# A change to a kernel

A Trainium2 kernel in raw Bass. Each change is traced through the code before it is run; then its result is given, and at the end why.

## The inputs

The reference program's inputs, by name, type and shape:

~~~text
L0_attn_x: float32 [2, 1024, 512]
L0_attn_Wq: float32 [512, 512]
L0_attn_bq: float32 [512]
L0_attn_Wk: float32 [512, 512]
L0_attn_bk: float32 [512]
L0_attn_Wv: float32 [512, 512]
L0_attn_bv: float32 [512]
L0_attn_Wo: float32 [512, 512]
L0_attn_bo: float32 [512]
L0_ffn_gate_w: float32 [1408, 512]
L0_ffn_up_w: float32 [1408, 512]
L0_ffn_down_w: float32 [512, 1408]
L0_ffn_gate_s: float32 [1408]
L0_ffn_up_s: float32 [1408]
L0_ffn_down_s: float32 [512]
~~~

## The kernel

This version passes the check below. Parts that the changes do not touch are left out, as marked.

~~~python
from contextlib import ExitStack
import concourse.bass as bass
from concourse import mybir
ALU = mybir.AluOpType
ACT = mybir.ActivationFunctionType
AX_X = mybir.AxisListType.X
F32 = mybir.dt.float32
F32R = mybir.dt.float32r
F16 = mybir.dt.float16
BF16 = mybir.dt.bfloat16
I32 = mybir.dt.int32
P = 128
NB, S, H = 2, 1024, 512
NH, D = 16, 32
INTER = 1408
KC = H // P
IT = INTER // P
CH = 512
CC = S // CH
TJ = CH // P
KT = S // P
HEADS = NB * NH
HALF = P // (D // 2)
VW = 3 * D + 1
VP = VW + 1
SCALE = float(1.0 / (D ** 0.5))
LN_EPS = 1e-5
NEG = -1e30
SHIFT = 55.0
SLOTS = 4
K_DOT = 3 * D
K_ALL = K_DOT + 3
S_PIECES = []
# ... lines 34 to 41 left out
M_ENTRY = 5
M_AFTER = 4
S_BANKS = [[piece] for piece in S_PIECES[:-2]] + [S_PIECES[-2:]]
S_BANKS.insert(M_ENTRY, [])
ST_PIECES = [(0, 0, 512, 0), (0, 512, 512, 512), (1, 128, 384, 128), (1, 512, 512, 512),
             (2, 256, 384, 256), (2, 640, 384, 640), (3, 384, 384, 384), (3, 768, 256, 768),
             (6, 768, 256, 768), (4, 512, 512, 512), (7, 768, 256, 896), (5, 640, 384, 640)]
KT_ORDER = list(dict.fromkeys(p[0] for p in ST_PIECES))
NPC = len(ST_PIECES)
NS = NPC - 1
assert len(S_BANKS) == NPC
def s_before(entry):
    return entry - (entry > M_ENTRY)
LAST_PIECE = [max(i for i, p in enumerate(ST_PIECES) if p[0] == kt) for kt in range(KT)]
P_OFF = [sum(S - P * k for k in range(kt)) for kt in range(KT + 1)]
PV_TERMS = [(kt, qt, part) for kt in KT_ORDER for qt in range(kt, KT) for part in range(2)]
PV_TERMS.sort(key=lambda term: (KT_ORDER.index(term[0]) // 2, term[1] >= KT // 2))
LAST_KEYS = [[kt for kt in KT_ORDER if kt <= qt][-1] for qt in range(KT)]
PV_LAST_FIRST = [term for term in PV_TERMS if term[1] < KT // 2][-1]
PV_COUNTS = [0, 5, 9, 9, 8, 10, 8, 8, 8, 2, 0, 5]
assert len(PV_COUNTS) == NPC and sum(PV_COUNTS) == len(PV_TERMS)
DVE_HIGH = [kt for kt in KT_ORDER if kt in (5, 7)]
POOL_LOW = [kt for kt in KT_ORDER if kt in (0, 1, 2, 3, 4, 6)]
DVE_LOW = [kt for kt in KT_ORDER if kt not in POOL_LOW]
assert not set(DVE_HIGH) & set(POOL_LOW)
FFN_COLS = KC * INTER
W_PIECE = 2 * H
FLAG_W = 768
FLAG_N = 3 * FFN_COLS // FLAG_W
FLAG_CH = -(-FLAG_N // (NB * CC))
FLAG_LAST = FLAG_N - (NB * CC - 1) * FLAG_CH
FLAG_BESIDE = range(FLAG_LAST - 1, FLAG_LAST)
assert FLAG_N * FLAG_W == 3 * FFN_COLS and FLAG_LAST >= 3
FFN_PIECE = 3 * FFN_COLS // HEADS
assert IT * H == FFN_COLS
def transformer_block(nc, x, wq, wk, wv, wo, bqk, bv, bo, ffn, gs, us, ds, cos, sin, shift_rows, out):
    ctx = ExitStack()
    with ctx:
        def sb(name, shape, dt, scope=ctx):
            return scope.enter_context(nc.sbuf_tensor(name, shape, dt))
        def sem(name):
            return ctx.enter_context(nc.semaphore(name))
        scratch = nc.dram_tensor("qk_scratch", [2, 4, HEADS, D // 2, S], F32, kind="Internal").ap()
        shift_copy = nc.dram_tensor("shift_copy", [1 + K_ALL - K_DOT, SLOTS * S], F32, kind="Internal").ap()
        ffn_copy = nc.dram_tensor("ffn_copy", [P, 3 * FFN_COLS], F32, kind="Internal").ap()
        with ExitStack() as under_xT:
            masked = sb("masked", [P, 2, 512], BF16, under_xT)
        xT_hi = sb("xT_hi", [P, KC, CH], F32R)
        xT_lo = sb("xT_lo", [P, KC, CH], F32R)
# ... lines 91 to 118 left out
        tok = sb("tok", [P, KT, NB, H], F32)
# ... lines 120 to 160 left out
            y_sb = sb("y_sb", [P, TJ, H], F32, stage_c2)
        ps = ctx.enter_context(nc.psum_tensor("ps", [P, 8, 512], F32))
        T_BANK, MM_BANK = 0, 4
        S_BANK, ST_BANK, O_BANK = 0, 3, 6
        RING = 3
        M_BANK = S_BANK + M_ENTRY % RING
# ... lines 167 to 185 left out
        t_hi = sem("t_hi")
        t_lo = sem("t_lo")
# ... lines 188 to 207 left out
        s_max = sem("s_max")
# ... lines 209 to 211 left out
        max_T = sem("max_T")
        max_in = [sem(f"max_in{k}") for k in range(SLOTS)]
        st_ps = sem("st_ps")
        exp_done = sem("exp_done")
# ... lines 216 to 222 left out
        o_done = sem("o_done")
# ... lines 224 to 231 left out
        xr_ready = sem("xr_ready")
        o_ps = sem("o_ps")
        x2_ready = sem("x2_ready")
        flag_ready = sem("flag_ready")
        g_ps = sem("g_ps")
        u_ps = sem("u_ps")
        silu_ready = sem("silu_ready")
        hid_ready = sem("hid_ready")
        hid_hi_done = sem("hid_hi_done")
        hid_lo_done = sem("hid_lo_done")
        down_ps = sem("down_ps")
        y_scaled = sem("y_scaled")
        y_ready = sem("y_ready")
        y_out = [sem(f"y_out{j}") for j in range(TJ)]
        N_CH = NB * CC
        block = ctx.enter_context(nc.Block())
        def stage_a_done(eng):
            eng.wait_ge(v32_ready, N_CH * TJ)
            eng.wait_ge(v2_ready, N_CH * TJ)
            eng.wait_ge(v3_ready, N_CH * TJ)
            eng.wait_ge(v_ps, N_CH * TJ)
            for k in range(2):
                eng.wait_ge(scr_out[k], 32 * 2 * N_CH)
        def stage_b_done(eng):
            eng.wait_ge(pv_done, HEADS)
            eng.wait_ge(o_done, HEADS)
            eng.wait_ge(st_ps, NPC * HEADS)
            eng.wait_ge(s_max, NS * HEADS)
            eng.wait_ge(max_T, HEADS)
        def stage_c1_done(eng):
            eng.wait_ge(x2_ready, N_CH * TJ)
        def chunks(eng):
            with eng.Fori(0, NB) as b:
                for cc in range(CC):
                    yield b, cc, b * CC + cc
        def t_bank(j, c2=False):
            return T_BANK + ((j + 2) % TJ if c2 else j)
        @block.sync
        def _(sp):
            def load_x(dst, c):
                b, cc = divmod(c, CC)
                return sp.dma_start(dst, x[b, cc * CH:(cc + 1) * CH, :].rearrange("(j p) h -> p j h", p=P))
# ... lines 274 to 290 left out
            def load_flag_piece(c, k):
                sp.wait_ge(flag_done, FLAG_CH * c + max(k - 1, 0))
                sp.dma_start(w_st[:, k % 2, 0:FLAG_W], ffn[:, bass.ds((FLAG_CH * c + k) * FLAG_W, FLAG_W)]).then_inc(w_in[k % 2], 16)
            def load_head(t, slot):
                q, k = scratch[0], scratch[1]
                at = bass.ds(t, 1)
                hi, both = slice(0, 2), slice(0, 4)
                for dst, rows, src, parts in ((q_st, slice(0, 32), q, hi), (q_st, slice(32, 96), q, both),
                                              (k_st, slice(0, 64), k, both), (k_st, slice(64, 96), k, hi)):
                    sp.dma_start(dst[rows, slot, :].bitcast(F32), src[parts, at, :, :].rearrange("r o i s -> r (o i) s")).then_inc(head_in[slot], 16)
            sp.dma_start(shift_copy, shift_rows).then_inc(shift_copied, 16)
            sp.wait_ge(w_lo_done, 6)
            for c in range(N_CH):
# ... lines 304 to 309 left out
                for p in range(4):
                    if c == N_CH - 1 and p == 2:
                        sp.wait_ge(qk_ps, 4 * N_CH)
                        for k in range(2):
                            sp.wait_ge(scr_out[k], 32 * 2 * CC)
                        sp.wait_ge(shift_copied, 16)
                        sp.dma_start(q_st[K_DOT + 2:K_ALL, :, :].rearrange("p t s -> p (t s)").bitcast(F32), shift_copy[0:1, :]).then_inc(q_rows, 16)
# ... lines 317 to 319 left out
                    for half, done, st in ((0, rot_hi, st_hi), (1, rot_lo, st_lo)):
                        sp.wait_ge(done, 4 * c + p + 1)
                        dst = scratch[p // 2, 2 * half:2 * half + 2, b * NH + p % 2 * HALF:b * NH + (p % 2 + 1) * HALF, :, cc * CH:(cc + 1) * CH]
                        sp.dma_start(dst.rearrange("e h i s -> (h i) e s"), st[:, p % 2, :, :].bitcast(F32)).then_inc(scr_out[p % 2], 16)
# ... lines 324 to 328 left out
            def load_max(u, slot):
                sp.wait_ge(max_T, u + 1)
                for part in range(2):
                    sp.dma_start(q_st[K_DOT + part:K_DOT + part + 1, slot, :].bitcast(F32), neg_max_T[part * KT:(part + 1) * KT, slot % 2, :]).then_inc(max_in[slot], 16)
            def b_step(t, j, last=False):
                if not (last and j >= SLOTS - 1):
                    load_max(t + 1, (j + 1) % SLOTS)
                cols = bass.ds(t * FFN_PIECE, FFN_PIECE)
                sp.dma_start(ffn_copy[:, cols], ffn[:, cols]).then_inc(ffn_copied, 16)
                if not last:
                    sp.wait_ge(st_ps, NPC * (t + 1))
                    load_head(t + SLOTS, j)
            stage_a_done(sp)
# ... lines 342 to 353 left out
            sp.dma_start(bo_sb[:, :], bo.partition_broadcast(P)).then_inc(c_in, 16)
            sp.dma_start(ds_sb[:, :], ds.partition_broadcast(P)).then_inc(c_in, 16)
            load_x(xr[:, 0, :, :], 0).then_inc(xr_in[0], 16)
            load_x(xr[:, 1, :, :], 1).then_inc(xr_in[1], 16)
            sp.wait_ge(ffn_copied, 16 * HEADS)
            for m, (dst, done) in enumerate(((wg_sb, gate_in), (wu_sb, up_in), (wd_sb, down_in))):
                sp.dma_start(dst[:, :, :].rearrange("p a n -> p (a n)").bitcast(F32), ffn_copy[:, m * FFN_COLS:(m + 1) * FFN_COLS]).then_inc(done, 16)
                if m < CC:
                    sp.wait_ge(x2_ready, TJ * (m + 1))
                    load_x(xr[:, m, :, :], CC + m).then_inc(xr_in[CC + m], 16)
            for b, cc, c in chunks(sp):
                for j in range(TJ):
                    sp.wait_ge(y_ready, TJ * c + j + 1)
                    sp.dma_start(out[bass.ds(b, 1), cc * CH + j * P:cc * CH + (j + 1) * P, :].rearrange("o p h -> (o p) h"), y_sb[:, j, :]).then_inc(y_out[j], 16)
            for j in range(TJ):
                sp.wait_ge(y_out[j], 16 * N_CH)
        @block.gpsimd
        def _(pool):
            pool.memset(ident[:, :], 0.0)
            pool.memset(ident_b[:, :], 0.0)
            pool.memset(mask_kq[:, :], 0.0)
            pool.memset(mask_qk[:, :], 0.0)
            pool.memset(eps[:, :], LN_EPS)
            pool.memset(v_sb[:, :, :, 3 * D:VP], 1.0).then_inc(consts, 1)
            pool.wait_ge(consts, 1)
# ... lines 379 to 394 left out
                def rest(j):
                    pool.wait_ge(v1_ready, TJ * c + j + 1)
                    pool.wait_ge(v2_ready, TJ * c + max(j - 1, 0))
                    pool.wait_ge(v3_ready, TJ * c + max(j - 1, 0))
                    v1 = v_sb[:, cc * TJ + j, bass.ds(b * NH, NH), 0:D]
                    pool.tensor_tensor(v_rest[:, j % 2, :].rearrange("p (h d) -> p h d", d=D),
                                       v32[:, j, :].rearrange("p (h d) -> p h d", d=D), v1, ALU.subtract).then_inc(rest_ready, 1)
                def third(j):
                    pool.wait_ge(v2_ready, TJ * c + j + 1)
                    v2 = v_sb[:, cc * TJ + j, bass.ds(b * NH, NH), D:2 * D]
                    v3 = v_sb[:, cc * TJ + j, bass.ds(b * NH, NH), 2 * D:3 * D]
                    pool.tensor_tensor(v3, v_rest[:, j % 2, :].rearrange("p (h d) -> p h d", d=D), v2, ALU.subtract).then_inc(v3_ready, 1)
# ... lines 407 to 415 left out
            def b_step(t, j):
                for kt in POOL_LOW:
                    pool.wait_ge(exp_done, NPC * t + LAST_PIECE[kt] + 1)
                    cols = slice(P_OFF[kt], P_OFF[kt + 1])
                    pool.tensor_tensor(p_lo[:, j % 2, cols], p32[:, cols], p_hi[:, j % 2, cols], ALU.subtract).then_inc(p_lo_pool, 1)
            with pool.Fori(0, HEADS // SLOTS) as it:
                for j in range(SLOTS):
# ... lines 423 to 425 left out
            for c in range(N_CH):
                pool.wait_ge(xr_in[c], 16)
                for j in range(TJ):
                    xt = xr[:, c % CC, j, :]
                    pool.tensor_tensor(xt, xt, bo_sb[:, :], ALU.add).then_inc(xr_ready, 1)
                if c == 0:
                    pool.wait_ge(flag_done, FLAG_N + 1)
                    pool.partition_all_reduce(flag_all[:, :], flag_part[:, :], P, bass.bass_isa.ReduceOp.max).then_inc(flag_ready, 1)
                    pool.wait_ge(flag_ready, 1)
                    pool.tensor_copy(flag_int[:, :], flag_all[:, :]).then_inc(flag_ready, 1)
            stage_c1_done(pool)
            for b, cc, c in chunks(pool):
                for i in range(IT):
                    pool.wait_ge(hid_hi_done, IT * c + i + 1)
                    pool.wait_ge(down_ps, IT * c + max(i - 2, 0))
                    pool.tensor_tensor(hid_lo[:, i % 3, :], hid[:, i % 2, :], hid_hi[:, i % 3, :].bitcast(F32), ALU.subtract).then_inc(hid_lo_done, 1)
                for j in range(TJ):
                    pool.wait_ge(y_scaled, TJ * c + j + 1)
                    pool.tensor_tensor(y_sb[:, j, :], y_sb[:, j, :], tok[:, cc * TJ + j, bass.ds(b, 1), :].rearrange("p o h -> p (o h)"), ALU.add).then_inc(y_ready, 1)
        @block.scalar
        def _(act):
            def std_of(n):
                act.wait_ge(ln_moments, n + 1)
                act.activation(std[:, :], moments[:, :, 1], ACT.Sqrt, bias=eps[:, 0:1]).then_inc(ln_std, 1)
            def transposed_hi(n, j, c2=False):
                act.wait_ge(t_ps, TJ * n + j + 1)
                act.copy(xT_hi[:, :, j * P:(j + 1) * P], ps[:, t_bank(j, c2), :].rearrange("p (k t) -> p k t", t=P)).then_inc(t_hi, 1)
            act.wait_ge(consts, 2)
            act.activation(std[:, 0:1], eps[:, 0:1], ACT.Sqrt).then_inc(sqrt_loaded, 1)
            act.wait_ge(sqrt_loaded, 1)
            std_of(0)
            def weight_hi(n):
                m, cols = n // 2, slice(n % 2 * 2, n % 2 * 2 + 2)
                act.wait_ge(w_in[n % 2], 16 * (n // 2 + 1))
                act.copy(w_hi[m][:, cols, :].rearrange("p a n -> p (a n)"), w_st[:, n % 2, :]).then_inc(w_hi_done, 1)
            weight_hi(0)
            transposed_hi(0, 0)
# ... lines 463 to 470 left out
            for c in range(N_CH):
                b, cc = divmod(c, CC)
                def evacuate(p):
                    n = 4 * c + p
                    act.wait_ge(qk_ps, n + 1)
                    if n >= 2:
                        act.wait_ge(rope_done, n - 1)
                    bank = MM_BANK + 2 * (p % 2)
                    act.activation(even[:, p % 2, :], ps[:, bank, :], ACT.Identity, bias=bqk_sb[:, 2 * p:2 * p + 1])
                    act.activation(odd[:, p % 2, :], ps[:, bank + 1, :], ACT.Identity, bias=bqk_sb[:, 2 * p + 1:2 * p + 2]).then_inc(eo_ready, 1)
                def high(p):
                    n = 4 * c + p
                    act.wait_ge(rope_done, n + 1)
                    if n >= 2:
                        act.wait_ge(scr_out[p % 2], 32 * (n // 2))
                    act.copy(st_hi[:, p % 2, :, :].rearrange("p e s -> p (e s)"),
                             rot[:, p % 2, :, :].rearrange("p e s -> p (e s)")).then_inc(rot_hi, 1)
# ... lines 488 to 500 left out
                if c == N_CH - 1:
                    high(3)
                def v_part(j, part, src, ready, done):
                    act.wait_ge(ready, TJ * c + j + 1)
                    act.copy(v_sb[:, cc * TJ + j, b * NH:(b + 1) * NH, part * D:(part + 1) * D],
                             src[:, j if part == 0 else j % 2, :].rearrange("p (h d) -> p h d", d=D)).then_inc(done, 1)
                def next_tile(j):
                    if c + 1 < N_CH:
                        act.wait_ge(v_ps, TJ * c + j + 1)
                        transposed_hi(c + 1, j)
# ... lines 511 to 524 left out
            def exp_piece(t, j, i):
                kt, q0, w, keep = ST_PIECES[i]
                act.wait_ge(st_ps, NPC * t + i + 1)
                at = P_OFF[kt] + keep - P * kt
                scores = ps[:, ST_BANK + i % RING, keep - q0:w]
                ins = act.activation(p32[:, at:at + q0 + w - keep], scores, ACT.Exp, scale=SCALE)
                if kt not in DVE_HIGH:
                    ins = act.activation(p_hi[:, j % 2, at:at + q0 + w - keep], scores, ACT.Exp, scale=SCALE)
                ins.then_inc(exp_done, 1)
            def b_step(t, j, it, first=False, last=False):
                def next_max():
                    act.wait_ge(max_T_ps, t + 2)
                    if not (first and j < 1):
                        act.wait_ge(max_in[(j - 1) % SLOTS], 32 * (it + (j - 1) // SLOTS + 1))
                    act.copy(neg_max_T[:, (j + 1) % 2, :], ps[0:2 * KT, M_BANK, 0:P]).then_inc(max_T, 1)
                def exps(kt):
                    if not (first and j == 0):
                        if kt in POOL_LOW:
                            act.wait_ge(p_lo_pool, len(POOL_LOW) * (t - 1) + POOL_LOW.index(kt) + 1)
                        else:
                            act.wait_ge(p_lo_dve, len(DVE_LOW) * (t - 1) + DVE_LOW.index(kt) + 1)
                    for i in range(NPC):
                        if ST_PIECES[i][0] == kt:
                            exp_piece(t, j, i)
                            if i == M_AFTER and not (last and j == SLOTS - 1):
                                next_max()
                if not (first and j < 2):
                    act.wait_ge(pv_done, t - 1)
                for kt in KT_ORDER:
                    exps(kt)
# ... lines 555 to 557 left out
            act.wait_ge(max_T_ps, 1)
            act.copy(neg_max_T[:, 0, :], ps[0:2 * KT, M_BANK, 0:P]).then_inc(max_T, 1)
            act.wait_ge(rope_done, 4 * N_CH)
            act.wait_ge(wo_in, 16)
            act.copy(wo_hi[:, :, :], wo_st[:, :, :]).then_inc(wo_hi_done, 1)
            stage_a_done(act)
            for j in range(SLOTS):
                b_step(j, j, 0, first=True)
            with act.Fori(1, HEADS // SLOTS - 1) as it:
                for j in range(SLOTS):
                    b_step(it * SLOTS + j, j, it)
            for j in range(SLOTS):
                b_step(HEADS - SLOTS + j, j, HEADS // SLOTS - 1, last=True)
            stage_b_done(act)
            def copy_tiles(c):
                b, cc = divmod(c, CC)
                act.wait_ge(ln_done, N_CH + c + 1)
                act.wait_ge(t_ps, TJ * (2 * N_CH + c))
                for j in range(TJ):
                    act.copy(xst_c[:, j, :], xh[:, cc * TJ + j, b, :]).then_inc(x2_tokens, 1)
            for j in range(TJ):
                transposed_hi(N_CH, j)
            for c in range(N_CH):
                if c + 1 < N_CH:
                    for j in range(TJ):
                        act.wait_ge(o_ps, TJ * c + j + 1)
                        transposed_hi(N_CH + c + 1, j)
                else:
                    for j in range(TJ):
                        act.wait_ge(o_ps, TJ * c + j + 1)
                        transposed_hi(2 * N_CH, j, c2=True)
                if c == N_CH - 2:
                    copy_tiles(0)
                std_of(N_CH + c)
            stage_c1_done(act)
            for c in range(N_CH):
                for i in range(IT):
# ... lines 595 to 597 left out
                    act.wait_ge(g_ps, n + 1)
                    act.wait_ge(hid_ready, IT * c + max(i - 1, 0))
                    act.activation(silu[:, i % 2, :], ps[:, T_BANK + 2 * (i % 2), :], ACT.Silu, scale=gs_sb[:, i:i + 1]).then_inc(silu_ready, 1)
                    act.wait_ge(hid_ready, n + 1)
                    act.wait_ge(down_ps, IT * c + max(i - 2, 0))
                    act.copy(hid_hi[:, i % 3, :], hid[:, i % 2, :]).then_inc(hid_hi_done, 1)
                if c + 1 < N_CH:
# ... lines 605 to 607 left out
        def _(dve):
            def ln_first(n, tiles):
                for j in range(TJ):
                    ins = dve.bn_stats(stats[:, j, :], tiles[j])
                ins.then_inc(ln_stats, 1)
                ln_moments_of(n)
            def ln_moments_of(n):
                dve.wait_ge(ln_stats, n + 1)
                for j in range(TJ):
                    ins = dve.bn_aggr(moments[:, j, :], stats[:, j, :])
                ins.then_inc(ln_moments, 1)
            def ln_second(n, tiles, outs):
                dve.wait_ge(ln_std, n + 1)
                dve.reciprocal(rstd[:, :], std[:, :]).then_inc(ln_rstd, 1)
                dve.wait_ge(ln_rstd, n + 1)
                for j in range(TJ):
                    ins = dve.tensor_scalar(outs[j], tiles[j], moments[:, j, 0:1], rstd[:, j:j + 1], ALU.subtract, ALU.mult)
                ins.then_inc(ln_done, 1)
            def transposed_lo(n, j, c2=False):
                tile = slice(j * P, (j + 1) * P)
                dve.wait_ge(t_hi, TJ * n + j + 1)
                dve.tensor_tensor(xT_lo[:, :, tile], ps[:, t_bank(j, c2), :].rearrange("p (k t) -> p k t", t=P),
                                  xT_hi[:, :, tile].bitcast(F32), ALU.subtract).then_inc(t_lo, 1)
            x_tiles = [x_st[:, j, :] for j in range(TJ)]
            xn_tiles = [xn[:, j, :] for j in range(TJ)]
            def weight_lo(n):
                m, cols = n // 2, slice(n % 2 * 2, n % 2 * 2 + 2)
                dve.wait_ge(w_hi_done, n + 1)
                dve.tensor_tensor(w_lo[m][:, cols, :].rearrange("p a n -> p (a n)"), w_st[:, n % 2, :],
                                  w_hi[m][:, cols, :].rearrange("p a n -> p (a n)").bitcast(F32), ALU.subtract).then_inc(w_lo_done, 1)
            dve.memset(flag_bits[:, :], 0).then_inc(flag_init, 1)
            dve.wait_ge(flag_init, 1)
            for j in range(TJ):
                dve.wait_ge(x_tile[j], 16)
                ins = dve.bn_stats(stats[:, j, :], x_tiles[j])
            ins.then_inc(ln_stats, 1)
            ln_moments_of(0)
            ln_second(0, x_tiles, xn_tiles)
# ... lines 646 to 656 left out
            for c in range(N_CH):
                cc = c % CC
                pos = slice(cc * CH, (cc + 1) * CH)
                def rotate(p):
# ... lines 661 to 670 left out
                    dve.wait_ge(pool_prod, n + 1)
                    dve.tensor_tensor(rot[:, p % 2, 1, :], ocos[:, p % 2, :], esin[:, p % 2, :], ALU.add).then_inc(rope_done, 1)
                def low(p):
                    n = 4 * c + p
                    dve.wait_ge(rot_hi, n + 1)
                    dve.tensor_tensor(st_lo[:, p % 2, :, :].rearrange("p e s -> p (e s)"), rot[:, p % 2, :, :].rearrange("p e s -> p (e s)"),
                                      st_hi[:, p % 2, :, :].rearrange("p e s -> p (e s)").bitcast(F32), ALU.subtract).then_inc(rot_lo, 1)
                def test_piece(k, c=c):
                    f = FLAG_CH * c + k
                    dve.wait_ge(w_in[k % 2], 16 * (3 + f // 2 + 1))
                    dve.wait_ge(flag_done, f)
                    dve.scalar_tensor_tensor(out=flag_bits[:, :], in0=w_st[:, k % 2, 0:FLAG_W].bitcast(I32), scalar=(1 << 12) - 1,
                                             in1=flag_bits[:, :], op0=ALU.bitwise_and, op1=ALU.bitwise_or).then_inc(flag_done, 1)
                def v_bias(j):
                    idx = TJ * c + j
                    dve.wait_ge(v_ps, idx + 1)
                    if c > 0:
                        dve.wait_ge(rest_ready, idx - TJ + 1)
                    dve.tensor_tensor(v32[:, j, :], ps[:, MM_BANK + j, :], bv_sb[:, :], ALU.add).then_inc(v32_ready, 1)
                def next_tile(j):
                    if c + 1 < N_CH:
                        transposed_lo(c + 1, j)
# ... lines 693 to 731 left out
            def max_piece(u, half, i, first=False):
                if i != M_ENTRY:
# ... lines 734 to 741 left out
                    for qt, k0, w, part in S_BANKS[i]:
# ... lines 743 to 748 left out
                        col += w
                    ins.then_inc(s_max, 1)
            def negate_max(u, half, step):
                if step == 0:
                    dve.wait_ge(s_max, NS * (u + 1))
                    dve.tensor_reduce(max8[:, :], row_max[:, half, :, :], AX_X, ALU.max).then_inc(max_step, 1)
                elif step == 1:
                    dve.wait_ge(max_step, 2 * u + 1)
                    dve.wait_ge(max_T_ps, u)
                    dve.tensor_scalar(neg_max[:, 0:KT], max8[:, :], -1.0, None, ALU.mult).then_inc(max_step, 1)
                else:
                    dve.wait_ge(max_step, 2 * u + 2)
                    dve.scalar_tensor_tensor(out=neg_max[:, KT:2 * KT], in0=max8[:, :], scalar=-1.0, in1=neg_max[:, 0:KT].bitcast(F32),
                                             op0=ALU.mult, op1=ALU.subtract).then_inc(max_ready, 1)
            def high(r, half, kt):
                cols = slice(P_OFF[kt], P_OFF[kt + 1])
                dve.wait_ge(exp_done, NPC * r + LAST_PIECE[kt] + 1)
                dve.tensor_copy(p_hi[:, half, cols], p32[:, cols]).then_inc(p_hi_dve, 1)
            def low(r, half, kt):
                cols = slice(P_OFF[kt], P_OFF[kt + 1])
                if kt not in DVE_HIGH:
                    dve.wait_ge(exp_done, NPC * r + LAST_PIECE[kt] + 1)
                else:
                    dve.wait_ge(p_hi_dve, len(DVE_HIGH) * r + DVE_HIGH.index(kt) + 1)
                dve.tensor_tensor(p_lo[:, half, cols], p32[:, cols], p_hi[:, half, cols], ALU.subtract).then_inc(p_lo_dve, 1)
            def output_parts(r, g):
                o = ps[:, O_BANK + g, 0:4 * VW].rearrange("p (q e) -> p q e", e=VW)
                q4 = slice(4 * g, 4 * g + 4)
                dve.wait_ge(o_done, r)
                dve.wait_ge(pv_first if g == 0 else pv_done, r + 1)
                dve.tensor_reduce(o_sum[:, q4, :], o[:, :, 0:3 * D].rearrange("p q (s d) -> p q d s", d=D), AX_X, ALU.add).then_inc(o_sums, 1)
                dve.reciprocal(o_rec[:, q4], o[:, :, 3 * D]).then_inc(o_parts, 1)
            def output(r):
                dve.wait_ge(o_parts, 2 * (r + 1))
                dst = tok[:, :, :, :].rearrange("p k b (h d) -> p k (b h) d", d=D)[:, :, bass.ds(r, 1), :].rearrange("p k o d -> p k (o d)")
                dve.tensor_tensor(dst, o_sum[:, :, :], o_rec[:, :].unsqueeze(2).broadcast_to([P, KT, D]), ALU.mult).then_inc(o_done, 1)
            SUMS_FIRST, SUMS_SECOND, OUTPUT = 10, 0, 1
            HIGH = {7: 2, 5: 3}
            LOW = {7: 4, 5: 6}
            assert sorted(HIGH, key=HIGH.get) == DVE_HIGH and sorted(LOW, key=LOW.get) == DVE_LOW
            def beside(j, i):
                for k, at in zip(FLAG_BESIDE, ((0, 3),)):
                    if at == (j, i):
                        test_piece(k)
                for kc, at in enumerate(((0, 8), (0, 11), (1, 6), (1, 11))):
                    if at == (j, i):
                        dve.wait_ge(flag_done, FLAG_N)
                        dve.wait_ge(wo_hi_done, 1)
                        dve.tensor_tensor(wo_lo[:, kc, :], wo_st[:, kc, :], wo_hi[:, kc, :].bitcast(F32), ALU.subtract).then_inc(wo_lo_done, 1)
            def b_step(t, j, scores=True, negate=True, before=True, two_before=True, first=False):
                half = (j + 1) % 2
                for i in range(NPC):
                    if scores:
                        max_piece(t + 2, j % 2, i, first=not negate and not before)
                    if two_before and i == SUMS_SECOND:
                        output_parts(t - 2, 1)
                    if negate and i < 3:
                        negate_max(t + 1, half, i)
                    if two_before and i == OUTPUT:
                        output(t - 2)
                    if before:
                        for kt in KT_ORDER:
                            if HIGH.get(kt) == i:
                                high(t - 1, half, kt)
                            if LOW.get(kt) == i:
                                low(t - 1, half, kt)
                    if before and i == SUMS_FIRST:
                        output_parts(t - 1, 0)
                    if first:
                        beside(j, i)
            b_step(-2, 0, negate=False, before=False, two_before=False)
            b_step(-1, 1, before=False, two_before=False)
            stage_a_done(dve)
            for j in range(SLOTS):
                if j == 2:
                    dve.wait_ge(wo_lo_done, KC)
                b_step(j, j, before=j > 0, two_before=j > 1, first=True)
            with dve.Fori(1, HEADS // SLOTS - 1) as it:
                for j in range(SLOTS):
                    b_step(it * SLOTS + j, j)
            for j in range(SLOTS + 1):
                t = HEADS - SLOTS + j
                b_step(t, j, scores=t + 2 < HEADS, negate=t + 1 < HEADS)
            output_parts(HEADS - 1, 1)
            output(HEADS - 1)
            stage_b_done(dve)
            def c_tiles(src, c):
                b, cc = divmod(c, CC)
                return [src[:, cc * TJ + j, b, :] for j in range(TJ)]
            dve.wait_ge(flag_done, FLAG_N)
            dve.tensor_reduce(flag_part[:, :], flag_bits[:, :], AX_X, ALU.max).then_inc(flag_done, 1)
            for j in range(TJ):
                transposed_lo(N_CH, j)
            for c in range(N_CH):
                x2 = c_tiles(tok, c)
                for j in range(TJ):
                    dve.wait_ge(o_ps, TJ * c + j + 1)
                    dve.wait_ge(xr_ready, TJ * c + j + 1)
                    dve.tensor_tensor(x2[j], ps[:, MM_BANK + j, :], xr[:, c % CC, j, :], ALU.add).then_inc(x2_ready, 1)
                    transposed_lo(N_CH + c + 1, j, c2=(c == N_CH - 1))
                    if j == 1 and c > 0:
                        ln_second(N_CH + c - 1, c_tiles(tok, c - 1), c_tiles(xh, c - 1))
                    if j > 0:
                        dve.wait_ge(x2_ready, TJ * c + j)
                        dve.bn_stats(stats[:, j - 1, :], x2[j - 1])
# ... lines 854 to 858 left out
            dve.wait_ge(c_in, 32)
            for c in range(N_CH):
                for i in range(IT):
                    n = IT * c + i
                    dve.wait_ge(u_ps, n + 1)
                    dve.wait_ge(silu_ready, n + 1)
                    dve.wait_ge(hid_lo_done, IT * c + max(i - 1, 0))
                    dve.scalar_tensor_tensor(out=hid[:, i % 2, :], in0=ps[:, T_BANK + 2 * (i % 2) + 1, :], scalar=us_sb[:, i:i + 1],
                                             in1=silu[:, i % 2, :], op0=ALU.mult, op1=ALU.mult).then_inc(hid_ready, 1)
                if c + 1 < N_CH:
                    for j in range(TJ):
                        transposed_lo(2 * N_CH + c + 1, j, c2=True)
                for j in range(TJ):
                    if j == 0:
                        dve.wait_ge(down_ps, IT * (c + 1))
                    dve.wait_ge(y_out[j], 16 * c)
                    dve.tensor_tensor(y_sb[:, j, :], ps[:, MM_BANK + j, :], ds_sb[:, :], ALU.mult).then_inc(y_scaled, 1)
        @block.tensor
        def _(pe):
            def transpose_tile(j, tokens, free=None, c2=False):
                if free is not None:
                    pe.wait_ge(t_lo, free)
                for kc in range(KC):
                    ins = pe.transpose(ps[:, t_bank(j, c2), kc * P:(kc + 1) * P], tokens[:, kc * P:(kc + 1) * P], ident[:, :])
                ins.then_inc(t_ps, 1)
            def product(dst, terms, low=None):
                for k, (w, m) in enumerate(terms):
                    if low is not None and k == 2 * KC:
                        pe.wait_ge(t_lo, low)
                    ins = pe.matmul(dst, w, m, start=(k == 0), stop=(k == len(terms) - 1))
                return ins
            THREE = ((0, xT_hi), (1, xT_hi), (0, xT_lo))
            pe.wait_ge(consts, 2)
            def a_chunk(c, first=False, last=False):
                pe.wait_ge(t_hi, TJ * (c + 1))
                for p in range(4):
                    pe.wait_ge(w_lo_done, 2 if p < 2 else 4)
                    if p < 2 and not first:
                        pe.wait_ge(v32_ready, TJ * c - 2 + 2 * p)
                    elif p >= 2:
                        pe.wait_ge(eo_ready, 4 * c + p - 1)
                    m, half = p // 2, p % 2
                    for eo in range(2):
                        cols = slice((2 * half + eo) * P, (2 * half + eo + 1) * P)
                        ins = product(ps[:, MM_BANK + 2 * half + eo, :],
                                      [(w_split[m][part][:, kc, cols], xT[:, kc, :]) for part, xT in THREE for kc in range(KC)],
                                      low=TJ * (c + 1) if p == 0 and eo == 0 else None)
                    ins.then_inc(qk_ps, 1)
                pe.wait_ge(w_lo_done, 6)
                for j in range(TJ):
                    pe.wait_ge(eo_ready, 4 * c + 3 + j // 2)
                    tile = slice(j * P, (j + 1) * P)
                    product(ps[:, MM_BANK + j, :],
                            [(xT[:, kc, tile], w_split[2][part][:, kc, :]) for part, xT in THREE for kc in range(KC)]).then_inc(v_ps, 1)
                    if not last and j >= 1:
                        if j == 1:
# ... lines 915 to 923 left out
            a_chunk(N_CH - 1, last=True)
            pe.wait_ge(t_lo, TJ * N_CH)
            def score_bank(u, slot, uses, i, first=False):
                if i == 0:
                    pe.wait_ge(head_in[slot], 64 * uses)
                if i == M_ENTRY + RING and not first:
                    pe.wait_ge(max_T, u)
                elif i == M_ENTRY + RING:
                    pe.wait_ge(s_max, s_before(M_ENTRY - RING) + 1)
                elif i >= RING:
                    pe.wait_ge(s_max, NS * u + s_before(i - RING) + 1)
                elif not first:
                    pe.wait_ge(s_max, NS * u - RING + i + 1)
                col = 0
                for qt, k0, w, _ in S_BANKS[i]:
                    ins = pe.matmul(ps[:, S_BANK + i % RING, col:col + w], q_st[0:K_DOT, slot, qt * P:(qt + 1) * P],
                                    k_st[0:K_DOT, slot, k0:k0 + w], start=True, stop=True)
                    col += w
                ins.then_inc(s_ps, 1)
            def transpose_max(v, first=False, scores=True):
                pe.wait_ge(max_ready, v + 1)
                if scores:
                    pe.wait_ge(s_max, NS * (v + 1) + s_before(M_ENTRY - RING) + 1)
                if not first:
                    pe.wait_ge(max_T, v)
                pe.transpose(ps[0:2 * KT, M_BANK, 0:P], neg_max[:, :].bitcast(F32), ident[:, :]).then_inc(max_T_ps, 1)
            def shifted_piece(t, slot, uses, i, first=False):
# ... lines 951 to 953 left out
                if not (first and i < RING):
                    pe.wait_ge(exp_done, NPC * t + i - RING + 1)
                diagonal = i == 0 or ST_PIECES[i - 1][0] != kt
                dst = ps[:, ST_BANK + i % RING, :]
                ins = pe.matmul(dst[:, 0:w], k_st[0:K_ALL, slot, kt * P:(kt + 1) * P], q_st[0:K_ALL, slot, q0:q0 + w],
                                start=True, stop=not diagonal)
                if diagonal:
                    d0 = P * kt - q0
                    ins = pe.matmul(dst[:, d0:d0 + P], ident_b[:, :], mask_kq[:, :], start=False, stop=True)
                ins.then_inc(st_ps, 1)
            def output_products(r, half, i, first=False):
                for kt, qt, part in PV_TERMS[sum(PV_COUNTS[:i]):sum(PV_COUNTS[:i + 1])]:
                    if qt == kt and part == 0:
                        if kt not in DVE_HIGH:
                            pe.wait_ge(exp_done, NPC * r + LAST_PIECE[kt] + 1)
                        else:
                            pe.wait_ge(p_hi_dve, len(DVE_HIGH) * r + DVE_HIGH.index(kt) + 1)
                        if kt in POOL_LOW:
                            pe.wait_ge(p_lo_pool, len(POOL_LOW) * r + POOL_LOW.index(kt) + 1)
                        else:
                            pe.wait_ge(p_lo_dve, len(DVE_LOW) * r + DVE_LOW.index(kt) + 1)
                    opens = kt == 0 and qt % 4 == 0 and part == 0
                    if opens and not first:
                        pe.wait_ge(o_parts, 2 * r - 1 + qt // 4)
                    at = P_OFF[kt] + (qt - kt) * P
                    ins = pe.matmul(ps[:, O_BANK + qt // 4, qt % 4 * VW:(qt % 4 + 1) * VW], (p_hi, p_lo)[part][:, half, at:at + P],
                                    v_sb[:, kt, bass.ds(r, 1), 0:VW].rearrange("p o e -> p (o e)"),
                                    start=opens, stop=(part == 1 and kt == LAST_KEYS[qt]), skip_group_check=True)
                    if (kt, qt, part) in (PV_LAST_FIRST, PV_TERMS[-1]):
                        ins.then_inc(pv_done if qt >= KT // 2 else pv_first, 1)
            def b_step(t, j, it, scores=True, maxima=True, shifted=True, before=True):
                for i in range(NPC):
                    if i == M_ENTRY and maxima:
                        transpose_max(t + 1, first=not shifted, scores=scores)
                    elif i != M_ENTRY and scores:
                        score_bank(t + 2, (j + 2) % SLOTS, it + (j + 2) // SLOTS + 1, i, first=not shifted and not maxima)
                    if shifted:
                        shifted_piece(t, j, it + 1, i, first=not before)
                    if before:
                        output_products(t - 1, (j + 1) % 2, i, first=(it == 0 and j == 1) if type(it) is int else False)
            b_step(-2, 2, -1, maxima=False, shifted=False, before=False)
            b_step(-1, 3, -1, shifted=False, before=False)
            pe.wait_ge(q_rows, 16)
            pe.wait_ge(k_rows, 16)
            pe.wait_ge(v32_ready, N_CH * TJ)
            pe.wait_ge(v2_ready, N_CH * TJ)
            pe.wait_ge(v3_ready, N_CH * TJ)
            for j in range(SLOTS):
                b_step(j, j, 0, before=j > 0)
            with pe.Fori(1, HEADS // SLOTS - 1) as it:
                for j in range(SLOTS):
                    b_step(it * SLOTS + j, j, it)
            for j in range(SLOTS + 1):
                t = HEADS - SLOTS + j
                b_step(t, j, HEADS // SLOTS - 1, scores=t + 2 < HEADS, maxima=t + 1 < HEADS, shifted=t < HEADS)
            stage_b_done(pe)
            pe.wait_ge(wo_lo_done, KC)
            def c2_tile(c, j):
                pe.wait_ge(x2_tokens, TJ * c + j + 1)
                transpose_tile(j, xst_c[:, j, :], TJ * (2 * N_CH + c), c2=True)
            def tokens(c, j):
                b, cc = divmod(c, CC)
                return tok[:, cc * TJ + j, b, :]
            for j in range(TJ):
                transpose_tile(j, tokens(0, j), TJ * N_CH)
            for c in range(N_CH):
                for j in range(TJ):
                    tile = slice(j * P, (j + 1) * P)
                    if c > 0:
                        pe.wait_ge(x2_ready, TJ * (c - 1) + j + 1)
                    pe.wait_ge(t_lo, TJ * (N_CH + c) + j + 1)
                    product(ps[:, MM_BANK + j, :],
                            [(xT[:, kc, tile], (wo_hi, wo_lo)[part][:, kc, :]) for part, xT in THREE for kc in range(KC)]).then_inc(o_ps, 1)
                    if c + 1 < N_CH:
                        transpose_tile(j, tokens(c + 1, j), TJ * (N_CH + c) + j + 1)
                    else:
                        c2_tile(0, j)
            def ffn_products(dt):
                def t(ap):
                    return ap if dt == F32R else ap.bitcast(F32)
                pe.wait_ge(gate_in, 16)
                pe.wait_ge(up_in, 16)
                def gate_up(c, i):
                    n = IT * c + i
                    if i >= 2:
                        pe.wait_ge(hid_ready, n - 1)
                    cols = slice(i * P, (i + 1) * P)
                    for k, (w, done) in enumerate(((wg_sb, g_ps), (wu_sb, u_ps))):
                        product(ps[:, T_BANK + 2 * (i % 2) + k, :],
                                [(t(w[:, kc, cols]), t(xT[:, kc, :])) for kc in range(KC) for xT in (xT_hi, xT_lo)]).then_inc(done, 1)
                def down(c, i, first):
                    if i == 0 and first:
                        pe.wait_ge(x2_ready, TJ * N_CH)
                        pe.wait_ge(down_in, 16)
                    elif i == 0:
                        pe.wait_ge(y_scaled, TJ * c)
                    pe.wait_ge(hid_hi_done, IT * c + i + 1)
                    pe.wait_ge(hid_lo_done, IT * c + i + 1)
                    for j in range(TJ):
                        tile = slice(j * P, (j + 1) * P)
                        for k, h in enumerate((hid_hi, hid_lo)):
                            ins = pe.matmul(ps[:, MM_BANK + j, :], t(h[:, i % 3, tile]), t(wd_sb[:, i, :]),
                                            start=(i == 0 and k == 0), stop=(i == IT - 1 and k == 1))
                    ins.then_inc(down_ps, 1)
                def c2_chunk(c, first=False, last=False):
                    pe.wait_ge(t_lo, TJ * (2 * N_CH + c + 1))
                    gate_up(c, 0)
                    for i in range(1, IT - 2):
                        gate_up(c, i)
                        down(c, i - 1, first)
                    gate_up(c, IT - 2)
                    gate_up(c, IT - 1)
                    for half in range(2):
                        if not last:
                            pe.wait_ge(hid_ready, IT * c + IT - 1 + half)
                            for j in range(2 * half, 2 * half + 2):
                                c2_tile(c + 1, j)
                        down(c, IT - 3 + half, first)
                    down(c, IT - 1, first)
# ... lines 1073 to 1082 left out
def kernel(L0_attn_x, L0_attn_Wq, L0_attn_bq, L0_attn_Wk, L0_attn_bk, L0_attn_Wv, L0_attn_bv, L0_attn_Wo, L0_attn_bo,
# ... lines 1084 to 1087 left out
    def rows_on_partitions(w):
        return np.ascontiguousarray(np.asarray(w).reshape(-1, P, w.shape[1]).transpose(1, 0, 2).reshape(P, -1))
    order = np.arange(H).reshape(2, HALF, D // 2, 2).transpose(0, 3, 1, 2).reshape(-1)
    def per_partition(v, n):
        return np.ascontiguousarray(np.asarray(v).reshape(n, P).T)
# ... lines 1093 to 1095 left out
    arrays = {
# ... lines 1097 to 1103 left out
        "cos": np.tile(np.cos(freqs).astype(np.float32), (HALF, 1)), "sin": np.tile(np.sin(freqs).astype(np.float32), (HALF, 1)),
# ... lines 1105 to 1107 left out
    aps = {k: nc.dram_tensor(f"in_{k}", v.shape, mybir.dt.from_np(v.dtype), kind="ExternalInput").ap() for k, v in arrays.items()}
    out = nc.dram_tensor("out", (NB, S, H), F32, kind="ExternalOutput").ap()
# ... lines 1110 to 1113 left out
~~~

## The check

Each version is built for the chip and then run in the instruction-level simulator with its race detector on. The run must end, and the outputs must be finite and agree with the reference within bounds. A version can fail by a data race, a semaphore race, a deadlock, NaN or inf, wrong values, a read of memory that it has not written, or a refusal by the build. The simulator fills memory that was never written with NaN and refuses most reads of bytes that still belong to an earlier tile.

## Change 1, to the kernel above

~~~diff
--- before.py
+++ after.py
@@ -241,7 +241,8 @@
         hid_lo_done = sem("hid_lo_done")
         down_ps = sem("down_ps")
         y_scaled = sem("y_scaled")
-        y_ready = sem("y_ready")
+        y_ps = sem("y_ps")
+        y_ready = [sem(f"y_ready{j}") for j in range(TJ)]
         y_out = [sem(f"y_out{j}") for j in range(TJ)]
         N_CH = NB * CC
         block = ctx.enter_context(nc.Block())
@@ -363,7 +364,7 @@
                     load_x(xr[:, m, :, :], CC + m).then_inc(xr_in[CC + m], 16)
             for b, cc, c in chunks(sp):
                 for j in range(TJ):
-                    sp.wait_ge(y_ready, TJ * c + j + 1)
+                    sp.wait_ge(y_ready[j], c + 1)
                     sp.dma_start(out[bass.ds(b, 1), cc * CH + j * P:cc * CH + (j + 1) * P, :].rearrange("o p h -> (o p) h"), y_sb[:, j, :]).then_inc(y_out[j], 16)
             for j in range(TJ):
                 sp.wait_ge(y_out[j], 16 * N_CH)
@@ -439,9 +440,9 @@
                     pool.wait_ge(hid_hi_done, IT * c + i + 1)
                     pool.wait_ge(down_ps, IT * c + max(i - 2, 0))
                     pool.tensor_tensor(hid_lo[:, i % 3, :], hid[:, i % 2, :], hid_hi[:, i % 3, :].bitcast(F32), ALU.subtract).then_inc(hid_lo_done, 1)
-                for j in range(TJ):
+                for j in range(0, TJ, 2):
                     pool.wait_ge(y_scaled, TJ * c + j + 1)
-                    pool.tensor_tensor(y_sb[:, j, :], y_sb[:, j, :], tok[:, cc * TJ + j, bass.ds(b, 1), :].rearrange("p o h -> p (o h)"), ALU.add).then_inc(y_ready, 1)
+                    pool.tensor_tensor(y_sb[:, j, :], y_sb[:, j, :], tok[:, cc * TJ + j, bass.ds(b, 1), :].rearrange("p o h -> p (o h)"), ALU.add).then_inc(y_ready[j], 1)
         @block.scalar
         def _(act):
             def std_of(n):
@@ -568,6 +569,9 @@
                     b_step(it * SLOTS + j, j, it)
             for j in range(SLOTS):
                 b_step(HEADS - SLOTS + j, j, HEADS // SLOTS - 1, last=True)
+            act.wait_ge(s_max, NS * HEADS)
+            for j in range(TJ):
+                transposed_hi(N_CH, j)
             stage_b_done(act)
             def copy_tiles(c):
                 b, cc = divmod(c, CC)
@@ -575,8 +579,6 @@
                 act.wait_ge(t_ps, TJ * (2 * N_CH + c))
                 for j in range(TJ):
                     act.copy(xst_c[:, j, :], xh[:, cc * TJ + j, b, :]).then_inc(x2_tokens, 1)
-            for j in range(TJ):
-                transposed_hi(N_CH, j)
             for c in range(N_CH):
                 if c + 1 < N_CH:
                     for j in range(TJ):
@@ -829,6 +831,8 @@
             for j in range(SLOTS + 1):
                 t = HEADS - SLOTS + j
                 b_step(t, j, scores=t + 2 < HEADS, negate=t + 1 < HEADS)
+            for j in range(TJ):
+                transposed_lo(N_CH, j)
             output_parts(HEADS - 1, 1)
             output(HEADS - 1)
             stage_b_done(dve)
@@ -837,8 +841,6 @@
                 return [src[:, cc * TJ + j, b, :] for j in range(TJ)]
             dve.wait_ge(flag_done, FLAG_N)
             dve.tensor_reduce(flag_part[:, :], flag_bits[:, :], AX_X, ALU.max).then_inc(flag_done, 1)
-            for j in range(TJ):
-                transposed_lo(N_CH, j)
             for c in range(N_CH):
                 x2 = c_tiles(tok, c)
                 for j in range(TJ):
@@ -868,11 +870,22 @@
                 if c + 1 < N_CH:
                     for j in range(TJ):
                         transposed_lo(2 * N_CH + c + 1, j, c2=True)
-                for j in range(TJ):
-                    if j == 0:
+                def scale(j):
+                    if j < TJ - 1:
+                        dve.wait_ge(y_ps, (TJ - 1) * c + j + 1)
+                    else:
                         dve.wait_ge(down_ps, IT * (c + 1))
                     dve.wait_ge(y_out[j], 16 * c)
                     dve.tensor_tensor(y_sb[:, j, :], ps[:, MM_BANK + j, :], ds_sb[:, :], ALU.mult).then_inc(y_scaled, 1)
+                def add_x2(j):
+                    dve.wait_ge(y_scaled, TJ * c + j + 1)
+                    dve.tensor_tensor(y_sb[:, j, :], y_sb[:, j, :], c_tiles(tok, c)[j], ALU.add).then_inc(y_ready[j], 1)
+                scale(0)
+                scale(1)
+                scale(2)
+                add_x2(1)
+                scale(3)
+                add_x2(3)
         @block.tensor
         def _(pe):
             def transpose_tile(j, tokens, free=None, c2=False):
@@ -883,7 +896,7 @@
                 ins.then_inc(t_ps, 1)
             def product(dst, terms, low=None):
                 for k, (w, m) in enumerate(terms):
-                    if low is not None and k == 2 * KC:
+                    if low is not None and k == len(terms) - KC:
                         pe.wait_ge(t_lo, low)
                     ins = pe.matmul(dst, w, m, start=(k == 0), stop=(k == len(terms) - 1))
                 return ins
@@ -981,8 +994,18 @@
                                     start=opens, stop=(part == 1 and kt == LAST_KEYS[qt]), skip_group_check=True)
                     if (kt, qt, part) in (PV_LAST_FIRST, PV_TERMS[-1]):
                         ins.then_inc(pv_done if qt >= KT // 2 else pv_first, 1)
+            def tokens(c, j):
+                b, cc = divmod(c, CC)
+                return tok[:, cc * TJ + j, b, :]
             def b_step(t, j, it, scores=True, maxima=True, shifted=True, before=True):
                 for i in range(NPC):
+                    if not shifted and before and i == 7:
+                        pe.wait_ge(o_done, NH)
+                        pe.wait_ge(s_max, NS * HEADS)
+                        pe.wait_ge(max_T, HEADS)
+                        pe.wait_ge(exp_done, NPC * HEADS)
+                        for k in range(TJ):
+                            transpose_tile(k, tokens(0, k), TJ * N_CH)
                     if i == M_ENTRY and maxima:
                         transpose_max(t + 1, first=not shifted, scores=scores)
                     elif i != M_ENTRY and scores:
@@ -1006,18 +1029,14 @@
             for j in range(SLOTS + 1):
                 t = HEADS - SLOTS + j
                 b_step(t, j, HEADS // SLOTS - 1, scores=t + 2 < HEADS, maxima=t + 1 < HEADS, shifted=t < HEADS)
-            stage_b_done(pe)
             pe.wait_ge(wo_lo_done, KC)
             def c2_tile(c, j):
                 pe.wait_ge(x2_tokens, TJ * c + j + 1)
                 transpose_tile(j, xst_c[:, j, :], TJ * (2 * N_CH + c), c2=True)
-            def tokens(c, j):
-                b, cc = divmod(c, CC)
-                return tok[:, cc * TJ + j, b, :]
-            for j in range(TJ):
-                transpose_tile(j, tokens(0, j), TJ * N_CH)
             for c in range(N_CH):
                 for j in range(TJ):
+                    if c == 0 and j == 2:
+                        stage_b_done(pe)
                     tile = slice(j * P, (j + 1) * P)
                     if c > 0:
                         pe.wait_ge(x2_ready, TJ * (c - 1) + j + 1)
@@ -1040,7 +1059,8 @@
                     cols = slice(i * P, (i + 1) * P)
                     for k, (w, done) in enumerate(((wg_sb, g_ps), (wu_sb, u_ps))):
                         product(ps[:, T_BANK + 2 * (i % 2) + k, :],
-                                [(t(w[:, kc, cols]), t(xT[:, kc, :])) for kc in range(KC) for xT in (xT_hi, xT_lo)]).then_inc(done, 1)
+                                [(t(w[:, kc, cols]), t(xT[:, kc, :])) for xT in (xT_hi, xT_lo) for kc in range(KC)],
+                                low=TJ * (2 * N_CH + c + 1) if i == 0 and k == 0 else None).then_inc(done, 1)
                 def down(c, i, first):
                     if i == 0 and first:
                         pe.wait_ge(x2_ready, TJ * N_CH)
@@ -1054,9 +1074,11 @@
                         for k, h in enumerate((hid_hi, hid_lo)):
                             ins = pe.matmul(ps[:, MM_BANK + j, :], t(h[:, i % 3, tile]), t(wd_sb[:, i, :]),
                                             start=(i == 0 and k == 0), stop=(i == IT - 1 and k == 1))
+                        if i == IT - 1 and j < TJ - 1:
+                            ins.then_inc(y_ps, 1)
                     ins.then_inc(down_ps, 1)
                 def c2_chunk(c, first=False, last=False):
-                    pe.wait_ge(t_lo, TJ * (2 * N_CH + c + 1))
+                    pe.wait_ge(t_hi, TJ * (2 * N_CH + c + 1))
                     gate_up(c, 0)
                     for i in range(1, IT - 2):
                         gate_up(c, i)
~~~

### Trace

1. The hunks in order.
- Semaphores: `y_ready` becomes a list of four, and `y_ps` is new.
- SP output loop: waits `y_ready[j] >= c + 1`.
- Pool tail: only j = 0 and 2, incrementing `y_ready[j]`.
- ACT: `transposed_hi(N_CH, j)` (banks 0-3, `xT_hi`, `t_hi`) moves before `stage_b_done(act)`, behind an `s_max` wait.
- DVE: `transposed_lo(N_CH, j)` (banks 0-3, `xT_lo`, `t_lo`) moves before `output_parts(HEADS - 1, 1)`.
- DVE tail: `scale(j)` waits `y_ps`, or `down_ps` for j = 3. `add_x2(1)` and `add_x2(3)` are new and read `tok`.
- PE `product`: the low wait moves to `len(terms) - KC`.
- PE `b_step`: transposes of `tokens(0, k)` are placed at i = 7 of the last step. `stage_b_done(pe)` moves to c = 0, j = 2.
- PE `gate_up`: hi terms come first, then lo, with `low=`. `down` increments `y_ps`. `c2_chunk` opens on `t_hi` instead of `t_lo`.

2. Are the output counts right? In chunk c, DVE makes `y_scaled` 4c+1 to 4c+4. Pool waits 4c+1 and 4c+3; DVE adds wait 4c+2 and 4c+4. Each `y_ready[j]` has one incrementing engine and gets 1 per chunk: after c = 0 it is 1, after c = 3 it is 4. SP waits c+1. `scale(j)` waits `y_out[j] >= 16 * c`, so the previous DMA has read `y_sb[:, j, :]`. The counts agree.

3. Is `y_ps` sound? `down(c, IT - 1, ...)` increments it after the k = 1 matmul for j = 0, 1, 2, so it reaches 3c+1, 3c+2 and 3c+3. `scale(j)` waits `(TJ - 1) * c + j + 1`, which is 1, 2, 3 for c = 0 and 10, 11, 12 for c = 3. The j = 3 instruction carries only `down_ps`. DVE reads bank 4+j while PE writes a later bank. The next chunk's first `down` waits `y_scaled >= TJ * c`, which covers all four reads. Nothing is open in bank 4+j when DVE reads it.

4. Does `add_x2` read a finished `tok` and a finished `y_sb`? The same-engine `y_sb` dependency is closed by `dve.wait_ge(y_scaled, TJ * c + j + 1)`, which is needed because the Trainium skill (VectorE) says the drain does not make a same-engine read after write safe. For `tok`, PE waits `x2_ready >= 16` before its first `down`, and `y_ps` follows from that PE stream.

5. Early transposes, PE side. The guard `not shifted and before and i == 7` holds only at t = 32: the two opening steps have `before=False`, all others have `shifted` true. `tokens(0, k)` is `tok[:, k, 0, :]`, heads 0 to 15. `o_done >= NH` = 16 covers them, and DVE writes of heads 30 and 31 go to b = 1 columns. Banks 0-2 were read by maxima (`s_max` full), bank 2 also by the ACT maxima copies (`max_T` full), and bank 3 by exponentials (`exp_done` full). The open PV groups sit in banks 6 and 7, so a start in banks 0-3 does not touch their bits.

6. Can this section deadlock? ACT finishes exponentials for t = 31, then waits `s_max`, already complete from the DVE step t = 29. PE at i < 7 needs `p_hi_dve` and `p_lo_dve` from DVE entries 2 to 6 of t = 32. DVE at i = 10 waits `pv_first`, which PE gives without needing `t_lo` beyond 16. DVE `transposed_lo` then waits for `t_hi` 17 to 20 from ACT, which needs only `t_ps`. The `stage_b_done` calls on ACT and PE come after that and wait for `output(31)`, which DVE reaches. No cycle is found.

7. Does early writing of `xT_hi` strike `masked`? `masked` is allocated and released just before `xT_hi`, so it may share those bytes. Lines of `max_piece` are left out, but its last instruction per bank increments `s_max`, and ACT waits `act.wait_ge(s_max, NS * HEADS)`. DVE had also left stage A before rewriting `xT_lo`.

8. Products before `stage_b_done(pe)`: j = 0 and 1 write banks 4 and 5, whose exponential reads are covered by `exp_done >= NPC * HEADS`. Banks 6 and 7 are first written at j = 2, behind the wait on `o_done`. The transposes of `tokens(1, 0)` and `tokens(1, 1)` are still b = 0, and they wait `t_lo` 17 and 18 before replacing banks 0 and 1.

9. `product`: in stage A and c1 there are 12 terms and `len - KC` is 8 = `2 * KC`, unchanged. In `gate_up` there are 8 terms, and the wait now stands before k = 4, the first `xT_lo` term. The `xT_lo` data is therefore protected. The removed wait at the top of `c2_chunk` had a second duty to test: it also released the transpose banks.

10. Which banks? `t_bank(j, True)` is `(j + 2) % 4`: tile 0 in bank 2, tile 1 in 3, tile 2 in 0, tile 3 in 1. `gate_up(c, 0)` with k = 0 writes `ps[:, T_BANK + 0, :]`, bank 0. Its first four matmuls, the first with `start=True`, are issued before the `t_lo` wait. DVE's `transposed_lo(n, 2, c2=True)` reads that same bank 0 after `t_hi >= 4n + 3`.

11. Does anything else order that read before that write? Take chunk 1, n = 9. PE waits `t_hi >= 40`, an ACT count. DVE starts tile 2 once `t_hi` is 39 and increments `t_lo` to 39 when done. ACT's printed `transposed_hi` for tile 3 waits only `t_ps`, never DVE's tile 2. The ACT lines around this call are left out; the printed helper holds no such wait. PE's preceding `down(0, 10)` waits `hid_hi_done` and `hid_lo_done`, whose chain comes from `hid_ready`, incremented before DVE enters `transposed_lo`. The transposes into banks 0 and 1 wait `t_lo` 4·(8+c+1), the previous chunk's count. `y_scaled` is waited on only in `down(1, 0)`, after `gate_up(1, 0)` and `gate_up(1, 1)`. So no printed edge exists.

12. Chunk 0, n = 8: DVE order is x2 tile 2, `transposed_lo(8, 2)`, x2 tile 3. A PE wait on `x2_ready >= 16` would cover tile 2, but the lines ahead of `c2_chunk` are partly left out, so this trip is undecided. Tile 3's bank 1 is written only by the k = 1 product, after the low wait, and is safe. Chunks 2 and 3 repeat chunk 1.

13. How does that show? The Trainium skill (PSUM) says a TensorE write and a VectorE read on one bank and quadrant at once raise a collision. Here the `xT_lo` residual could also be taken from overwritten data. In usual timing PE spends the last two `down` calls while DVE reads, so values may well come out right. A detector working from ordering would still report the pair.

14. Weighing: the output tail, the early transposes and the bank hand-over at the end of stage B all close. The remaining fault is bank 0 in `gate_up(c, 0)` for c ≥ 1, where `pe.wait_ge(t_hi, ...)` replaced the only wait for DVE's read. The forecast is a data race on PSUM bank 0 between PE's gate matmul and DVE's `transposed_lo` of tile 2.

Verdict before the run: it fails with a data race (chance of passing: 10 in 100).

### Result

The version failed with a data race.

~~~text
PsumBankConflict: PSUM bank conflict (core 0): PE WRITE(ps) and the earlier DVE READ(ps) both use PSUM bank 0, partitions 0-31, and nothing orders them: the earlier instruction is DVE instruction #1297 and engine PE is only synchronized with DVE instructions through #1285.
Prior Instruction I-4087 : DVE TensorTensor wait:S[t_hi]>=35 out=[dt.float32r@xT_lo_set+256:[[2048, 128], [512, 4], [1, 128]]] in=[dt.float32@ps_set:[[4096, 128], [1, 512]], dt.float32@xT_hi_set+256:[[2048, 128], [512, 4], [1, 128]]] op=AluOpType.subtract  update:S[t_lo]++1
Current Instruction I-7604 :  PE Matmult wait:S[t_hi]>=36 out=[dt.float32@ps_set:[[4096, 128], [1, 512]]] in=[dt.float32r@xT_hi_set:[[2048, 128], [1, 512]], dt.float32r@wg_sb_set:[[5632, 128], [1, 128]]] start_tensor_calc=True stop_tensor_calc=False tile_size=(128, 128) tile_position=(0, 0) 
~~~

## Trying a fix

Steps 10 and 11 found this; the run decides chunk 0, left open in step 12. DVE's read, `t_hi` >= 35, is n = 8, tile 2; PE's gate matmul waits `t_hi` >= 36. Before writing bank 0, PE must also wait for `t_lo` >= 35, for every chunk `4(8+c)+3`.

~~~diff
--- before.py
+++ after.py
@@ -1080,4 +1080,5 @@
                 def c2_chunk(c, first=False, last=False):
                     pe.wait_ge(t_hi, TJ * (2 * N_CH + c + 1))
+                    pe.wait_ge(t_lo, TJ * (2 * N_CH + c) + 3)
                     gate_up(c, 0)
                     for i in range(1, IT - 2):
~~~

The added wait orders DVE's tile 2 read of bank 0 before the first gate matmul. Tile 3 uses bank 1, first written after the full low wait, and tiles 0 and 1 are covered by their order on DVE. DVE reaches the count without these products, so no cycle arises. The remaining risk is a second fault in the output tail, which the stopped run may not have reached; its counts close on paper. Chance of passing: 88 in 100.

The patched version passed the check.

The run confirms that with DVE's tile 2 read ordered before the gate product the whole check passes, output tail included; the patched version was not run on a chip. The patch cures the fault. It gives up the overlap of the first four hi products with DVE's reads of tiles 0 to 2 and keeps the one with tile 3. The same wait could stand at the head of `gate_up` for i = 0. No run tested a single hunk alone.

## Why change 1 failed

The deciding rule is in the message and in the Trainium skill (PSUM): TensorE writing and VectorE reading one bank and quadrant at once raises `PSUM_COLLISION`. Before the change, `c2_chunk` opened on the full `t_lo` count, which put all four DVE reads ahead of the first write. On a chip, an overlap of the two would raise that error and could give wrong data, and the matmul could also replace data still to be subtracted.

The trace in hindsight. Steps 9 to 11 decided it: the removed `t_lo` wait also protected the transpose bank. Step 14 is too narrow: it places the fault "for c ≥ 1", but the reported pair is in chunk 0, which step 12 had left undecided because of left-out lines; the message settles that nothing there orders the pair. Step 6 is wrong in one detail: the terms that PE takes at i < 7 are the first 49 of `PV_TERMS`, all with `kt` 0 to 3, so none waits for `p_hi_dve` or `p_lo_dve`. Those waits begin at i = 8 with `kt` 7, after the early transposes; DVE's entries 2 to 6 need neither `t_hi` nor `t_lo`, so the step's conclusion stands. The same pair in chunks 1 to 3 is likely, not shown by the run, since step 11 leans on left-out ACT lines; step 7 leans on left-out `max_piece` lines. The patched version keeps the early transposes and the new output tail, so the simulator accepts what steps 2 to 8 closed; that says nothing about the chip.

To carry over. When a wait on a later operand is moved past the first matmuls of a product, check whether it also guarded another engine's read of the PSUM bank those matmuls write, not just the operand's bytes.
